# A change to a kernel

A Trainium2 kernel in raw Bass. Each change is traced through the code before it is run; then its result is given, and at the end why.

## The inputs

From the reference program:

~~~python
kernel_name = 'mk_seq_preln_d1_jaxref_r8_be3f04'
_drawn_inputs = setup_inputs
def setup_inputs(seed: int=0):
    np.random.seed(seed)
    _w = jnp.asarray
    def _L0_attn_setup():
        import jax, jax.numpy as jnp
        import numpy as np
        D_INNER, DT_RANK, D_STATE = (256, 64, 16)
        B_SZ, L = (2, 128)
        key = jax.random.key(seed)
        ks = jax.random.split(key, 4)
        x = jax.random.normal(ks[0], (B_SZ, L, D_INNER), dtype=jnp.float32)
        W_xproj = jax.random.normal(ks[1], (DT_RANK + 2 * D_STATE, D_INNER), dtype=jnp.float32) * (1.0 / np.sqrt(D_INNER))
        W_dt = jax.random.normal(ks[2], (D_INNER, DT_RANK), dtype=jnp.float32) * (1.0 / np.sqrt(DT_RANK))
        b_dt = jax.random.normal(ks[3], (D_INNER,), dtype=jnp.float32) * 0.01
        A_log = jnp.log(jnp.broadcast_to(jnp.arange(1, D_STATE + 1, dtype=jnp.float32), (D_INNER, D_STATE)))
        D = jnp.ones((D_INNER,), dtype=jnp.float32)
        return {'x': x, 'W_xproj': W_xproj, 'W_dt': W_dt, 'b_dt': b_dt, 'A_log': A_log, 'D': D}
    _L0_attn_in = _L0_attn_setup()
    def _L0_ffn_setup():
        import jax, jax.numpy as jnp
        import numpy as np
        B, S, D_IN, D_OUT, E = (4, 128, 256, 256, 32)
        MASK_DENSITY = 0.3
        THRESH = 0.5
        key = jax.random.key(seed)
        k_x, k_w, k_m, k_r = jax.random.split(key, 4)
        x = jax.random.normal(k_x, (B, S, D_IN), dtype=jnp.float32)
        bound = np.sqrt(1.0 / D_IN) * np.sqrt(3.0)
        weight = jax.random.uniform(k_w, (D_OUT, D_IN), minval=-bound, maxval=bound, dtype=jnp.float32)
        scale = jnp.ones((D_OUT,), dtype=jnp.float32)
        expert_masks = (jax.random.uniform(k_m, (E, D_OUT, D_IN)) < MASK_DENSITY).astype(jnp.float32)
        router_w = 0.01 * jax.random.normal(k_r, (E, D_IN), dtype=jnp.float32)
        return {'x': x, 'weight': weight, 'scale': scale, 'expert_masks': expert_masks, 'router_w': router_w}
    _L0_ffn_in = _L0_ffn_setup()
    _d = {'L0_attn_x': _L0_attn_in['x'], 'L0_attn_W_xproj': _L0_attn_in['W_xproj'], 'L0_attn_W_dt': _L0_attn_in['W_dt'], 'L0_attn_b_dt': _L0_attn_in['b_dt'], 'L0_attn_A_log': _L0_attn_in['A_log'], 'L0_attn_D': _L0_attn_in['D'], 'L0_ffn_weight': _L0_ffn_in['weight'], 'L0_ffn_scale': _L0_ffn_in['scale'], 'L0_ffn_expert_masks': _L0_ffn_in['expert_masks'], 'L0_ffn_router_w': _L0_ffn_in['router_w']}
    _x0 = _d['L0_attn_x']
    _d['L0_attn_x'] = jax.random.normal(jax.random.fold_in(jax.random.key(seed), 1), (2, 1024, 256), dtype=_x0.dtype)
    del _x0
    return _d
def setup_inputs(seed=0):
    import zlib
    import numpy as np
    out = dict(_drawn_inputs(seed))
    spreads = {'L0_attn_D': (1.0, 0.2), 'L0_ffn_scale': (1.0, 0.2)}
    factors = {'L0_attn_b_dt': 8.0}
    for name, (base, spread) in spreads.items():
        noise = np.random.default_rng([zlib.crc32(name.encode()), seed]).standard_normal(out[name].shape)
        drawn = base * np.exp(spread * noise) if base else spread * noise
        out[name] = jnp.asarray(drawn.astype(out[name].dtype))
    for name, factor in factors.items():
        out[name] = (out[name] * factor).astype(out[name].dtype)
    return out
~~~

## The kernel

This version passes the check below. Parts that the changes do not touch are left out, as marked.

~~~python
import concourse.bass as bass
from concourse import mybir
from contextlib import ExitStack
P = 128
B, L, D = 2, 1024, 256
R, N = 64, 16
E = 32
T = B * L
TB = T // P
LB = L // P
DH = D // P
HC = 512
LH = L // HC
M = 64
TILES = 64
SLOTS = TILES * M
BLOCKS = SLOTS // P
QUADS = TILES // 4
LOADS = QUADS // 2
ROW = 2 * D + 2
RING = 4
GROUPS = B * DH
TURNS = GROUPS * N
MASK_FROM = N + 4
SKIP = 2 * T
EPS = 1e-5
C_ID, C_TRI, C_ONE, C_RE, C_TILE, C_GO, C_TOK, C_END = 0, 128, 256, 384, 416, 480, 992, 1008
def selective_scan_then_routed_ternary_ffn(nc, x, w_xproj, w_dt, b_dt, a_log, d_skip,
# ... lines 29 to 31 left out
    ALU, ACT, AX = mybir.AluOpType, mybir.ActivationFunctionType, mybir.AxisListType
    xs = nc.dram_tensor("sorted_tokens", (SLOTS, ROW), fp32, kind="Internal").ap()
    ctx = ExitStack()
    with ctx:
        def sb(name, shape, dt=fp32):
            return ctx.enter_context(nc.sbuf_tensor(name, shape, dt))
        def sem(name):
            return ctx.enter_context(nc.semaphore(name))
# ... lines 40 to 48 left out
        xnT = sb("xnT", [P, DH, T])
        rows = sb("rows", [P, TB, ROW])
        delta_and_u = rows[:, :, :].rearrange("p t c -> p (t c)")
        delta = delta_and_u[:, 0:DH * T].rearrange("p (h l) -> p h l", h=DH)
        u = delta_and_u[:, DH * T:2 * DH * T].rearrange("p (h l) -> p h l", h=DH)
# ... lines 54 to 88 left out
        before = prod[:, :, :].rearrange(flat)
# ... lines 90 to 95 left out
        bc_mid = early[:, 10 * HC:11 * HC].bitcast(bf16).rearrange("p (c n) -> p c n", c=LH)
        bc_low = early[:, 11 * HC:12 * HC].bitcast(bf16).rearrange("p (c n) -> p c n", c=LH)
        w_neg, w_pos = (early[:, n * HC:(n + 1) * HC].rearrange("p (h i) -> p h i", h=DH) for n in range(12, 14))
        after = dA[:, :, :].rearrange(flat)
        diff, ex, cand, where = (after[:, n * TB * E:(n + 1) * TB * E].rearrange("p (t e) -> p t e", t=TB)
                                 for n in range(4))
        upto = cand.rearrange("p t e -> p (t e)")
        past = after[:, 4 * TB * E:4 * TB * E + TILES * E].rearrange("p (t e) -> p t e", e=E)
        xsT = xn[:, :, :].rearrange("p t d -> p (t d)")[:, 0:2 * 2 * 4 * 3 * M // 2].bitcast(fp16).rearrange(
            "p (j b q t) -> p j b q t", j=2, b=2, q=4)
        xsT_tiles = xsT.rearrange("p j b q (s t) -> p j (b q) s t", t=M)
        y_sb = cb[:, :, :].rearrange("p j (q t d) -> p (j q) t d", t=2, d=D)
        high_low = rows[:, :, 0:D].bitcast(fp16)
        x1 = rows[:, :, D:2 * D]
        top_w, token = rows[:, :, 2 * D], rows[:, :, 2 * D + 1]
        xn2T = prod[:, :, :].rearrange(flat).rearrange("p (h l) -> p h l", h=DH)
        mx = sb("mx", [P, TB])
        se = sb("se", [P, TB])
        spare = route[:, 1, L // 2:L]
        first = sb("first", [P, TB])
        oh = spare[:, 0:TB * E // 2].bitcast(bf16).rearrange("p (t e) -> p t e", t=TB)
        cnt, cnt_t, ntile, incl, base = (spare[:, TB * E // 2 + n * E:TB * E // 2 + (n + 1) * E] for n in range(5))
        cnt, cnt_t = cnt.bitcast(i32), cnt_t.bitcast(i32)
        pos_f = sb("pos_f", [P, TB])
        pos = sb("pos", [P, TB], i32)
        te_f = route[:, 0, L // 2:L // 2 + TILES]
        te = sb("te", [P, TILES], i32)
        no_token = sb("no_token", [P, 8])
        to_token = sb("to_token", [P, 8], i32)
        zero = sb("zero", [P, ROW // 2])
        bank = ctx.enter_context(nc.psum_tensor("bank", [P, 8, HC], fp32))
        yacc = bank[:, 0:2, :].rearrange("p c n -> p (c n)")
        b_ps = [bank[:, 4 - 2 * n:6 - 2 * n, :].rearrange("p c n -> p (c n)") for n in range(2)]
        c_ps = bank[:, 6, :]
        w_ps = bank[:, 7, :]
        rw_ps = w_ps[:, 0:DH * E]
        mask_ps = w_ps[:, 0:DH * D // 2].bitcast(bf16)
        s_x = [sem(f"x_loaded{q}") for q in range(4)]
        s_cst = sem("constants_loaded")
        s_early = sem("early_weights_loaded")
        s_alog = sem("a_log_loaded")
        s_late = sem("late_weights_loaded")
        s_mask = [sem(f"mask_loaded{j}") for j in range(4)]
        s_zero = sem("zeros_ready")
        s_zeroed = sem("sorted_zeroed")
        s_cast = sem("constants_cast")
        s_wq = sem("ternary_ready")
        s_wps = sem("weights_transposed")
        s_wsb = sem("weights_evacuated")
        s_w2 = sem("second_layer_weights_evacuated")
        s_amul = sem("a_exp_ready")
        s_a = sem("a_ready")
        s_ve = sem("variance_ready")
        s_lnv = sem("log_variance_ready")
        s_r0 = sem("rstd_guess")
        s_rstd = sem("rstd_ready")
        s_xn = sem("xn_ready")
        s_xnpool = sem("xn_ready_from_gpsimd")
        s_xnps = sem("xn_transposed")
        s_xnsb = sem("xnT_ready")
        s_xd = sem("projected")
        s_low = sem("xd_ready")
        s_bchi = sem("bc_high_ready")
        s_rest = sem("bc_rest_ready")
        s_bcmid = sem("bc_middle_ready")
        s_bclow = sem("bc_low_ready")
        s_bc3 = sem("bc3_ready")
        s_z = sem("z_ready")
        s_abs = sem("abs_ready")
        s_exp = sem("softplus_exp_ready")
        s_soft = sem("log1p_ready")
        s_delta = sem("delta_ready")
        s_u = sem("u_ready")
        s_diag = sem("diag_ready")
        s_pick = sem("pick_ready")
        s_idbf = sem("bf16_identity_ready")
        s_sign = sem("weight_signs_ready")
        s_dve = sem("dve_step")
        s_bready = sem("b_ready")
        s_cready = sem("c_ready")
        s_cevac = sem("c_evacuated")
        s_da = sem("decay_ready")
        s_bx = sem("bx_ready")
        s_scan = sem("scan_done")
        s_prod = sem("product_ready")
        s_sum = sem("product_summed")
        s_mps = sem("mask_transposed")
        s_wt = sem("mask_evacuated")
        s_wm = sem("expert_weights_ready")
        s_yT = sem("yT_ready")
        s_yps = sem("y_transposed")
        s_x1 = sem("x1_ready")
        s_xn2 = sem("xn2_ready")
        s_hi = sem("high_parts_ready")
        s_lo = sem("low_parts_ready")
        s_x2ps = sem("xn2_transposed")
        s_x2T = sem("xn2T_ready")
        s_logit = sem("logits_ready")
        s_diff = sem("diff_ready")
        s_ex = sem("exp_ready")
        s_oh = sem("onehot_ready")
        s_inblk = sem("ranks_in_expert_ready")
        s_rank = sem("ranks_ready")
        s_pos = sem("positions_ready")
        s_te = sem("tile_experts_ready")
        s_scat = sem("scattered")
        s_xs = [sem(f"sorted_loaded{j}") for j in range(4)]
        s_xs0 = sem("first_quad_loaded")
        s_tps = sem("quad_transposed")
        s_tsb = sem("quad_evacuated")
        s_mm = sem("quad_multiplied")
        s_none = sem("no_token_found")
        s_to = sem("to_token_ready")
        s_ysb = sem("tiles_scaled")
        s_fin = sem("block_finished")
        s_out = [sem(f"quad_sent{f}") for f in range(4)]
        s_pad = sem("padding_zeroed")
        s_topw = sem("softmax_weights_ready")
        x_v = x.rearrange("b (t p) d -> p b t d", p=P)
        out_v = out.rearrange("b l d -> (b l) d")
        EARLY, LATE = 3, 4
        lanes = slice(R, 96)
        PROMPT = 2
        POOLED = TB - 4
        Q4 = TB // 4
        y_bank = (6, 4, 2, 0)
        SOFT_AT = {1: 2, 4: 3, 11: 4, 13: 5, 15: 6, 17: 7}
        DELTA_AT = {2: 2, 5: 3, 12: 4, 14: 5, 16: 6, 18: 7}
        PROJECT_AT = {7: 0, 9: 1}
        HIGH_AT = {8: 0, 10: 1}
        MIDDLE_AT = {11: 0, 13: 1}
        x2_bank = (4, 4, 4, 2)
        xn_bank = (2, 3, 6, 7)
        block = ctx.enter_context(nc.Block())
        @block.sync
        def _(sp):
            for q in range(4):
                sp.dma_start(x_sb[:, 4 * q:4 * q + 4, :], x_v[:, q // 2, 4 * (q % 2):4 * (q % 2) + 4, :]).then_inc(s_x[q], 16)
            sp.dma_start(w_nat[:, :, :], weight.rearrange("(h p) i -> p h i", p=P)).then_inc(s_late, 16)
            sp.dma_start(rw_nat[:, :], router_w).then_inc(s_late, 16)
            sp.dma_start(dsk[:, :], d_skip.rearrange("(h p) -> p h", p=P),
                         allow_slow_non_contiguous=True).then_inc(s_late, 16)
            sp.dma_start(scale_bc[:, :], scale.partition_broadcast(P)).then_inc(s_late, 16)
            sp.wait_ge(s_zero, 1)
            sp.wait_ge(s_scan, 1)
            sp.dma_start(xs.rearrange("(p t) (a c) -> p (t a) c", p=P, a=2),
                         zero[:, :].unsqueeze(1).to_broadcast([P, BLOCKS * 2, ROW // 2])).then_inc(s_zeroed, 16)
            def load_mask(e, j):
                sp.dma_start(mask_sb[:, j, :, :], masks[bass.ds(e, 1), :, :].rearrange("e (h p) i -> p (e h) i", p=P)
                             ).then_inc(s_mask[j], 16)
            for j in range(4):
                load_mask(j, j)
            with sp.Fori(1, E // 4) as i:
                for j in range(4):
                    sp.wait_ge(s_mps, i * 4 + (j - 3))
                    load_mask(i * 4 + j, j)
            xs_v = xs.rearrange("(g t p) c -> g p t c", t=4, p=P)
            sp.wait_ge(s_scat, 16 * TB)
            for g in range(LOADS):
                if g >= 4:
                    sp.wait_ge(s_tps, 2 * g - 6)
                    sp.wait_ge(s_fin, 4 * g - 12)
                if g == 0:
                    sp.dma_start(xs_sb[:, 0, 0:2, :], xs_v[0, :, 0:2, :]).then_inc(s_xs0, 16)
                    sp.dma_start(xs_sb[:, 0, 2:4, :], xs_v[0, :, 2:4, :]).then_inc(s_xs[0], 16)
                else:
                    sp.dma_start(xs_sb[:, g % 4, :, :], xs_v[g]).then_inc(s_xs[g % 4], 16)
        @block.gpsimd
        def _(pool):
            pool.memset(zero[:, :], 0.0).then_inc(s_zero, 1)
            pool.wait_ge(s_late, 16 * LATE)
            pool.wait_ge(s_cst, 16)
            pool.tensor_scalar(w_neg[:, :, :], w_nat[:, :, :], -0.25, None, ALU.is_lt).then_inc(s_sign, 1)
            pool.tensor_scalar(w_pos[:, :, :], w_nat[:, :, :], 0.25, None, ALU.is_gt).then_inc(s_sign, 1)
            pool.wait_ge(s_sign, 2)
            pool.tensor_tensor(w_nat[:, :, :], w_pos[:, :, :], w_neg[:, :, :], ALU.subtract).then_inc(s_wq, 1)
            for dh in range(DH):
                pool.tensor_scalar(diag_d[:, dh, :], ident, dsk[:, dh:dh + 1], None, ALU.mult).then_inc(s_diag, 1)
            pool.wait_ge(s_rstd, 2)
            for t in range(POOLED, TB):
                pool.tensor_scalar(xn[:, t, :], x_sb[:, t, :], mv[:, t, 0:1], rstd[:, t:t + 1],
                                   ALU.subtract, ALU.mult).then_inc(s_xnpool, 1)
            def product(k, j, head=False):
                pool.wait_ge(s_cevac, k * 2 + 2)
                pool.wait_ge(s_scan, k + 1)
                if not head:
                    pool.wait_ge(s_sum, k - 3)
                pool.tensor_tensor(prod[:, j, :], h[:, j, :], cb[:, j % 2, :], ALU.mult).then_inc(s_prod, 1)
            def bc_subtract_high(c):
                pool.wait_ge(s_bchi, c + 1)
                pool.tensor_tensor(bc_rest[lanes, c, :], xd[lanes, c * HC:(c + 1) * HC], bc3[lanes, L + c * HC:L + (c + 1) * HC],
                                   ALU.subtract).then_inc(s_rest, 1)
                pool.wait_ge(s_rest, c + 1)
            def bc_subtract_middle(c):
                pool.wait_ge(s_bcmid, c + 1)
                pool.tensor_tensor(bc_low[lanes, c, :], bc_rest[lanes, c, :], bc_mid[lanes, c, :], ALU.subtract).then_inc(s_bclow, 1)
                pool.wait_ge(s_bclow, c + 1)
            for k in range(N):
                product(k, k % RING, head=(k < RING))
                if k in HIGH_AT or k in MIDDLE_AT:
                    pool.wait_ge(s_prod, k + 1)
                if k in HIGH_AT:
                    bc_subtract_high(HIGH_AT[k])
                if k in MIDDLE_AT:
                    bc_subtract_middle(MIDDLE_AT[k])
            with pool.Fori(N // RING, TURNS // RING) as i:
                for j in range(RING):
                    product(i * RING + j, j)
            for q in range(Q4):
                pool.wait_ge(s_hi, q + 1)
                pool.tensor_tensor(high_low[:, 4 * q:4 * q + 4, D:2 * D], xn[:, 4 * q:4 * q + 4, :],
                                   high_low[:, 4 * q:4 * q + 4, 0:D], ALU.subtract).then_inc(s_lo, 1)
            pool.wait_ge(s_x2ps, Q4)
            pool.wait_ge(s_hi, Q4)
            pool.wait_ge(s_lo, Q4)
            pool.memset(xsT_tiles[:, :, :, 1, :].rearrange("p j a t -> p (j a) t"), 0.0).then_inc(s_pad, 1)
            pool.wait_ge(s_zeroed, 16)
            pool.wait_ge(s_lo, Q4)
            pool.wait_ge(s_topw, 2)
            for t in range(TB):
                if t == 0 or t == PROMPT:
                    pool.wait_ge(s_pos, 1 if t == 0 else 2)
                pool.indirect_dma_start(xs, bass.IndirectOffsetOnAxis(ap=pos[:, t:t + 1], axis=0),
                                        rows[:, t, :], None).then_inc(s_scat, 16)
            for q in range(QUADS):
                f = q % 4
                for blk in range(2):
                    pool.wait_ge(s_fin, q * 2 + (blk + 1))
                    pool.indirect_dma_start(out_v, bass.IndirectOffsetOnAxis(ap=to_token[:, 2 * f + blk:2 * f + blk + 1], axis=0),
                                            y_sb[:, f, blk, :], None, bounds_check=T - 1, oob_is_err=False).then_inc(s_out[f], 16)
            for f in range(4):
                pool.wait_ge(s_out[f], 32 * (QUADS // 4))
        @block.scalar
        def _(act):
            act.dma_start(cst[:, :], consts).then_inc(s_cst, 16)
            act.dma_start(wx_nat[:, :], w_xproj).then_inc(s_early, 16)
            act.dma_start(wd_nat[:, :, :], w_dt.rearrange("(h p) r -> p h r", p=P)).then_inc(s_early, 16)
            act.dma_start(bdt[:, :], b_dt.rearrange("(h p) -> p h", p=P),
                          allow_slow_non_contiguous=True).then_inc(s_early, 16)
            act.dma_start(alog[:, :, :], a_log.rearrange("(h p) n -> p h n", p=P)).then_inc(s_alog, 16)
            act.preload_act_table_set("natural_log_exp_and_others")
            def rstd_guess(n, blocks):
                act.wait_ge(s_ve, n)
                act.activation(lnv[:, blocks], ve[:, blocks], ACT.Ln).then_inc(s_lnv, 1)
                act.wait_ge(s_lnv, n)
                act.activation(r0[:, blocks], lnv[:, blocks], ACT.Exp, scale=-0.5).then_inc(s_r0, 1)
            def xnT_out(b, q, src):
                act.wait_ge(s_xnps, DH * LH * b + q + 1)
                dh, c = q % DH, q // DH
                act.activation(xnT[:, dh, b * L + c * HC:b * L + (c + 1) * HC], src, ACT.Copy).then_inc(s_xnsb, 1)
            def low_out(b, c, src):
                act.wait_ge(s_xd, LH * b + c + 1)
                if b:
                    act.wait_ge(s_z, DH * LH)
                    act.wait_ge(s_bc3, LH)
                act.activation(xd[:, c * HC:(c + 1) * HC], src[0:96, :], ACT.Copy).then_inc(s_low, 1)
            def soft_part(m, src):
                dh = m // 2 % DH
                bias = bdt[:, dh:dh + 1]
                act.wait_ge(s_z, m + 1)
                if m >= 4:
                    act.wait_ge(s_delta, m - 3)
                act.activation(zb[:, m % 4, :], src, ACT.Identity, bias=bias)
                act.activation(soft[:, m % 4, :], src, ACT.Abs, bias=bias).then_inc(s_abs, 1)
                act.wait_ge(s_abs, m + 1)
                act.activation(soft[:, m % 4, :], soft[:, m % 4, :], ACT.Exp, scale=-1.0).then_inc(s_exp, 1)
                act.wait_ge(s_exp, m + 1)
                act.activation(soft[:, m % 4, :], soft[:, m % 4, :], ACT.Ln, bias=1.0).then_inc(s_soft, 1)
            def bc_move(c, part):
                src = (bc_mid, bc_low)[part]
                act.activation(bc3[32 * part:32 * part + 32, L + c * HC:L + (c + 1) * HC], src[lanes, c, :],
                               ACT.Copy).then_inc(s_bc3, 1)
            rstd_guess(1, slice(0, LB))
            wd_ps, wx_ps = bank[0:R, 6, 0:D], bank[:, 6, D:D + DH * 96]
            act.wait_ge(s_wps, 1)
            act.activation(wxT[:, :, :], wx_ps.rearrange("p (h k) -> p h k", h=DH), ACT.Copy).then_inc(s_wsb, 1)
            act.activation(wdT[:, :], wd_ps, ACT.Copy).then_inc(s_wsb, 1)
            for q in range(DH * LH):
                xnT_out(0, q, bank[:, q, :])
            act.wait_ge(s_alog, 16)
            act.activation(a_exp[:, :, :], alog[:, :, :], ACT.Exp).then_inc(s_amul, 1)
            low_out(0, 0, bank[:, 4, :])
            rstd_guess(2, slice(LB, TB))
            low_out(0, 1, bank[:, 5, :])
            for m in range(2):
                soft_part(m, bank[:, m, :])
            for q in range(DH * LH):
                xnT_out(1, q, bank[:, xn_bank[q], :])
            def c_row(k, j, c, head=False):
                if not head and c == 0:
                    act.wait_ge(s_prod, k - 1)
                act.wait_ge(s_cready, k * 2 + (c + 1))
                act.activation(cb[:, j % 2, c * HC:(c + 1) * HC], c_ps, ACT.Copy).then_inc(s_cevac, 1)
            def mask_out(e):
                act.wait_ge(s_mps, e + 1)
                act.activation(wT[:, bass.ds(e, 1), :, :].rearrange("p e h o -> p (e h o)"), mask_ps, ACT.Copy).then_inc(s_wt, 1)
            def decay(g, n, j, k, head=False):
                if not head:
                    act.wait_ge(s_scan, k - 3)
                b, dh = g // DH, g % DH
                act.activation(dA[:, j, :], delta[:, dh, b * L:(b + 1) * L], ACT.Exp,
                               scale=a_neg[:, dh, bass.ds(n, 1)]).then_inc(s_da, 1)
            def y_out(g, c=None):
                act.wait_ge(s_sum, N * (g + 1) if c is None else TURNS + c)
                cols = slice(0, L) if c is None else slice(c * HC, (c + 1) * HC)
                act.activation(yT[:, g // DH, g % DH, cols], yacc[:, cols], ACT.Copy).then_inc(s_yT, 1)
            def turn(g, n, j, k, head=False, mask=None, before=None):
                c_row(k, j, 0, head=head)
                if mask is not None:
                    mask_out(mask)
                if before is not None:
                    before()
                c_row(k, j, 1, head=head)
            act.wait_ge(s_a, 1)
            act.wait_ge(s_delta, 2)
            decay(0, 0, 0, 0, head=True)
            for k in range(N):
                if k + 1 == N:
                    act.wait_ge(s_delta, 4)
                    decay(1, 0, 0, k + 1)
                else:
                    decay(0, k + 1, (k + 1) % RING, k + 1, head=(k + 1 < RING))
                turn(0, k, k % RING, k, head=(k < 2))
                if k in SOFT_AT:
                    soft_part(SOFT_AT[k], w_ps)
                if k in PROJECT_AT:
                    low_out(1, PROJECT_AT[k], w_ps)
            for g in range(1, GROUPS):
                base = g * N
                for n in range(RING):
                    k = base + n
                    decay(g, n + 1, (n + 1) % RING, k + 1)
                    turn(g, n, n, k, mask=k - MASK_FROM if 0 <= k - MASK_FROM < E else None,
                         before=(lambda: y_out(g - 1)) if n == 2 else None)
                    if k in SOFT_AT:
                        soft_part(SOFT_AT[k], w_ps)
# ... lines 432 to 440 left out
                with act.Fori(1, N // RING - 1) as i:
                    for j in range(RING):
                        if j + 1 < RING:
                            decay(g, i * RING + (j + 1), j + 1, i * RING + (base + j + 1))
                        else:
                            decay(g, i * RING + RING, 0, i * RING + (base + RING))
                        turn(g, None, j, i * RING + (base + j), mask=i * RING + (base + j - MASK_FROM) if masked else None)
                for n in range(N - RING, N):
                    k = base + n
                    if n + 1 < N:
                        decay(g, n + 1, (n + 1) % RING, k + 1)
                    elif g + 1 < GROUPS:
                        decay(g + 1, 0, 0, k + 1)
                    turn(g, n, n % RING, k, mask=k - MASK_FROM if masked else None)
            act.activation(ident16[:, :], ident, ACT.Copy).then_inc(s_cast, 1)
            act.activation(tri_bf[:, :], cst[:, C_TRI:C_TRI + P], ACT.Copy).then_inc(s_cast, 1)
# ... lines 457 to 464 left out
            def xn2T_out(q):
                act.wait_ge(s_x2ps, q + 1)
                act.activation(xn2T[:, :, q * HC:(q + 1) * HC], bank[:, x2_bank[q]:x2_bank[q] + 2, :], ACT.Copy).then_inc(s_x2T, 1)
            def high_part(q):
                act.wait_ge(s_xn2, 4 * q + 4)
                act.activation(high_low[:, 4 * q:4 * q + 4, 0:D], xn[:, 4 * q:4 * q + 4, :], ACT.Copy).then_inc(s_hi, 1)
# ... lines 471 to 482 left out
            def quad_out(q, j, head=False):
                act.wait_ge(s_tps, q + 1)
                if not head:
                    act.wait_ge(s_mm, q - 1)
                act.activation(xsT_tiles[:, j, :, 0::2, :], bank[:, j, :].bitcast(fp16).rearrange("p (a s t) -> p a s t", s=2, t=M),
                               ACT.Copy).then_inc(s_tsb, 1)
# ... lines 489 to 495 left out
        def _(dve):
            step = [0]
            def then_next(ins):
                step[0] += 1
                ins.then_inc(s_dve, 1)
                dve.wait_ge(s_dve, step[0])
            def norm_stats(blocks, src=x_sb, between=None):
                for t in range(blocks.start, blocks.stop):
                    if x_wait and t % 4 == 0:
                        dve.wait_ge(s_x[t // 4], 16)
                    last = dve.bn_stats(st[:, t, :], src[:, t, :])
                then_next(last)
                if between is not None:
                    between(0)
                for t in range(blocks.start, blocks.stop):
                    last = dve.bn_aggr(mv[:, t, :], st[:, t, :])
                then_next(last)
                dve.tensor_scalar(ve[:, blocks], mv[:, blocks, 1], EPS, None, ALU.add).then_inc(s_ve, 1)
                if between is not None:
                    between(1)
            def norm_apply(n, blocks, done, src=x_sb, apply=None):
                dve.wait_ge(s_r0, n)
                then_next(dve.tensor_tensor(rr[:, blocks], r0[:, blocks], r0[:, blocks], ALU.mult))
                then_next(dve.tensor_tensor(rt[:, blocks], rr[:, blocks], ve[:, blocks], ALU.mult))
                then_next(dve.tensor_scalar(rr[:, blocks], rt[:, blocks], -0.5, 1.5, ALU.mult, ALU.add))
                dve.tensor_tensor(rstd[:, blocks], rr[:, blocks], r0[:, blocks], ALU.mult).then_inc(s_rstd, 1)
                dve.wait_ge(s_rstd, n)
                for t in range(blocks.start, blocks.stop if apply is None else apply):
                    dve.tensor_scalar(xn[:, t, :], src[:, t, :], mv[:, t, 0:1], rstd[:, t:t + 1],
                                      ALU.subtract, ALU.mult).then_inc(done, 1)
            def bc_parts():
# ... lines 527 to 532 left out
                for n, one in enumerate(steps):
                    for c in range(LH):
                        if n:
                            dve.wait_ge(s_dve, step[0] - 1)
                        else:
                            dve.wait_ge(s_low, c + 1)
                        one(c).then_inc(s_dve, 1)
# ... lines 540 to 543 left out
            def bc_high(c):
                dve.wait_ge(s_low, LH + c + 1)
                dve.tensor_copy(bc3[lanes, L + c * HC:L + (c + 1) * HC], xd[lanes, c * HC:(c + 1) * HC]).then_inc(s_bchi, 1)
            def bc_middle(c):
                dve.wait_ge(s_rest, c + 1)
                dve.tensor_copy(bc_mid[lanes, c, :], bc_rest[lanes, c, :]).then_inc(s_bcmid, 1)
            def delta_u(m):
                b, dh, c = m // 4, m // 2 % DH, m % 2
                cols = slice(b * L + c * HC, b * L + (c + 1) * HC)
                dve.wait_ge(s_soft, m + 1)
                dve.scalar_tensor_tensor(delta[:, dh, cols], zb[:, m % 4, :], 0.0, soft[:, m % 4, :], ALU.max, ALU.add).then_inc(s_delta, 1)
                dve.wait_ge(s_delta, m + 1)
                dve.tensor_tensor(u[:, dh, cols], delta[:, dh, cols], xnT[:, dh, cols], ALU.mult).then_inc(s_u, 1)
            x_wait = True
            norm_stats(slice(0, LB))
            norm_apply(1, slice(0, LB), s_xn)
            dve.wait_ge(s_cst, 16)
            then_next(dve.tensor_tensor(pick[:, :], ident[0:96, 0:32], ident[0:96, 32:64], ALU.add))
            dve.tensor_tensor(pick[:, :], pick[:, :], ident[0:96, 64:96], ALU.add).then_inc(s_pick, 1)
            dve.tensor_copy(ident_bf[:, :], ident).then_inc(s_idbf, 1)
            norm_stats(slice(LB, TB))
            norm_apply(2, slice(LB, TB), s_xn, apply=POOLED)
            dve.wait_ge(s_amul, 1)
            dve.tensor_scalar(a_neg[:, :, :], a_exp[:, :, :], -1.0, None, ALU.mult).then_inc(s_a, 1)
            bc_parts()
            for m in range(2):
                delta_u(m)
            def scan(g, k, j, head=False):
                b, dh = g // DH, g % DH
                dve.wait_ge(s_bready, k + 1)
                dve.tensor_tensor(b_ps[j % 2], b_ps[j % 2], u[:, dh, b * L:(b + 1) * L], ALU.mult).then_inc(s_bx, 1)
                dve.wait_ge(s_bx, k + 1)
                dve.wait_ge(s_da, k + 1)
                if not head:
                    dve.wait_ge(s_prod, k - 3)
                dve.tensor_tensor_scan(h[:, j, :], dA[:, j, :], b_ps[j % 2], 0.0, ALU.mult, ALU.add).then_inc(s_scan, 1)
            dve.wait_ge(s_u, 2)
            for k in range(N):
                scan(0, k, k % RING, head=(k < RING))
                if k in DELTA_AT:
                    delta_u(DELTA_AT[k])
                if k in HIGH_AT:
                    bc_high(HIGH_AT[k])
                if k in MIDDLE_AT:
                    bc_middle(MIDDLE_AT[k])
            dve.wait_ge(s_u, 4)
            for n in range(RING):
                scan(1, N + n, n)
                if N + n in DELTA_AT:
                    delta_u(DELTA_AT[N + n])
            with dve.Fori(1, N // RING) as i:
                for j in range(RING):
                    scan(1, i * RING + (N + j), j)
            dve.wait_ge(s_u, 8)
            for g in range(2, GROUPS):
                with dve.Fori(0, N // RING) as i:
                    for j in range(RING):
                        scan(g, i * RING + (g * N + j), j)
            x_wait = False
            for half in range(2):
                for g in range(2 * half, 2 * half + 2):
                    dve.wait_ge(s_yps, g + 1)
                    four = slice(4 * g, 4 * g + 4)
                    dve.tensor_tensor(x1[:, four, :], bank[:, y_bank[g]:y_bank[g] + 2, :].rearrange("p c (t d) -> p (c t) d", d=D),
                                      x_sb[:, four, :], ALU.add).then_inc(s_x1, 1)
                dve.wait_ge(s_x1, 2 * half + 2)
                norm_stats(slice(half * LB, (half + 1) * LB), x1)
                norm_apply(3 + half, slice(half * LB, (half + 1) * LB), s_xn2, x1)
            for half in range(2):
                t = slice(half * LB, (half + 1) * LB)
                logits = bank[:, 6 + half, 0:LB * E].rearrange("p (t e) -> p t e", e=E)
                from_end = cst[:, C_RE:C_RE + E].unsqueeze(1).to_broadcast([P, LB, E])
                dve.wait_ge(s_logit, half + 1)
                then_next(dve.tensor_reduce(mx[:, t], logits, AX.X, ALU.max))
                dve.tensor_tensor(diff[:, t, :], logits, mx[:, t].unsqueeze(2).to_broadcast([P, LB, E]), ALU.subtract).then_inc(s_diff, 1)
                dve.wait_ge(s_diff, half + 1)
                then_next(dve.scalar_tensor_tensor(cand[:, t, :], diff[:, t, :], 0.0, from_end, ALU.is_equal, ALU.mult))
                then_next(dve.tensor_reduce(first[:, t], cand[:, t, :], AX.X, ALU.max))
                dve.tensor_tensor(oh[:, t, :], from_end, first[:, t].unsqueeze(2).to_broadcast([P, LB, E]), ALU.is_equal).then_inc(s_oh, 1)
            for half in range(2):
                t = slice(half * LB, (half + 1) * LB)
                dve.wait_ge(s_ex, half + 1)
                then_next(dve.tensor_reduce(se[:, t], ex[:, t, :], AX.X, ALU.add))
                dve.reciprocal(top_w[:, t], se[:, t])
                dve.tensor_copy(token[:, t], cst[:, C_TOK + half * LB:C_TOK + (half + 1) * LB]).then_inc(s_topw, 1)
            dve.wait_ge(s_rank, 1)
            then_next(dve.tensor_tensor_scan(upto[:, :], cst[:, C_GO:C_GO + E * TB], bank[:, 6, :], 0.0, ALU.mult, ALU.add))
            then_next(dve.tensor_scalar(cnt[:, :], upto[:, TB - 1::TB], float(M - 1), None, ALU.add))
            dve.tensor_tensor(where[:, :, :], bank[:, 5, :].rearrange("p (t e) -> p t e", e=E),
                              upto[:, :].rearrange("p (e t) -> p t e", e=E), ALU.add).then_inc(s_inblk, 1)
            then_next(dve.tensor_scalar(cnt_t[:, :], cnt[:, :], M.bit_length() - 1, None, ALU.arith_shift_right))
            then_next(dve.tensor_copy(ntile[:, :], cnt_t[:, :]))
            then_next(dve.tensor_tensor_scan(incl[:, :], cst[:, C_ONE:C_ONE + E], ntile[:, :], 0.0, ALU.mult, ALU.add))
            then_next(dve.tensor_tensor(base[:, :], incl[:, :], ntile[:, :], ALU.subtract))
            dve.wait_ge(s_inblk, 1)
            for t in (slice(0, PROMPT), slice(PROMPT, TB)):
                then_next(dve.scalar_tensor_tensor(where[:, t, :], base[:, :].unsqueeze(1).to_broadcast([P, t.stop - t.start, E]),
                                                   float(M), where[:, t, :], ALU.mult, ALU.add))
                then_next(dve.tensor_tensor(where[:, t, :], where[:, t, :], oh[:, t, :], ALU.mult))
                then_next(dve.tensor_reduce(pos_f[:, t], where[:, t, :], AX.X, ALU.add))
                dve.tensor_copy(pos[:, t], pos_f[:, t]).then_inc(s_pos, 1)
            then_next(dve.tensor_tensor(past[:, :, :], incl[:, :].unsqueeze(1).to_broadcast([P, TILES, E]),
                                        cst[:, C_TILE:C_TILE + TILES].unsqueeze(2).to_broadcast([P, TILES, E]), ALU.is_le))
            then_next(dve.tensor_reduce(te_f[:, :], past[:, :, :], AX.X, ALU.add))
            dve.tensor_scalar(te[:, :], te_f[:, :], float(E - 1), None, ALU.min).then_inc(s_te, 1)
            dve.wait_ge(s_wt, E)
            dve.wait_ge(s_w2, 2)
            for e in range(0, E, 8):
                eight = wT[:, e:e + 8, :, :].rearrange("p e h o -> p e (h o)")
                dve.tensor_tensor(eight, eight, wqT[:, :, :].rearrange("p h o -> p (h o)").unsqueeze(1).to_broadcast([P, 8, DH * D]),
                                  ALU.mult).then_inc(s_wm, 1)
            def finish(q, s, times, sent=None):
                f, rows_of = s % 4, xs_sb[:, s // 2, 2 * (s % 2):2 * (s % 2) + 2, :]
                here = slice(2 * f, 2 * f + 2)
                dve.wait_ge(s_xs0 if s == 0 and sent is None else s_xs[s // 2], times)
                if sent is not None:
                    dve.wait_ge(s_out[f], sent)
                dve.tensor_scalar(no_token[:, here], rows_of[:, :, 2 * D + 1], 0.0, float(SKIP), ALU.is_equal, ALU.mult).then_inc(s_none, 1)
                dve.wait_ge(s_mm, q + 1)
                dve.tensor_tensor(y_sb[:, f, :, :], bank[:, 2 + f, :].rearrange("p (t d) -> p t d", t=2),
                                  scale_bc[:, :].unsqueeze(1).to_broadcast([P, 2, D]), ALU.mult).then_inc(s_ysb, 1)
                dve.wait_ge(s_none, q + 1)
                dve.scalar_tensor_tensor(to_token[:, here], no_token[:, here], -1.0, rows_of[:, :, 2 * D + 1],
                                         ALU.add, ALU.add).then_inc(s_to, 1)
                dve.wait_ge(s_ysb, q + 1)
                dve.wait_ge(s_to, q + 1)
                for blk in range(2):
                    dve.scalar_tensor_tensor(y_sb[:, f, blk, :], y_sb[:, f, blk, :], rows_of[:, blk, 2 * D:2 * D + 1],
                                             rows_of[:, blk, D:2 * D], ALU.mult, ALU.add).then_inc(s_fin, 1)
            for s in range(8):
                finish(s, s, 16, sent=32 if s >= 4 else None)
            with dve.Fori(1, QUADS // 8) as i:
                for s in range(8):
                    finish(i * 8 + s, s, i * 16 + 16, sent=i * 64 + 32 * (s // 4))
        @block.tensor
        def _(pe):
            wd_ps, wx_ps = bank[0:R, 6, 0:D], bank[:, 6, D:D + DH * 96]
            pe.wait_ge(s_cst, 16)
            pe.wait_ge(s_early, 16 * EARLY)
            for dh in range(DH):
                pe.transpose(wx_ps[:, 96 * dh:96 * dh + 96], wx_nat[:, dh * P:(dh + 1) * P], ident[0:96, 0:96])
            for dh in range(DH):
                mm = pe.transpose(wd_ps[:, dh * P:(dh + 1) * P], wd_nat[:, dh, :], ident)
            mm.then_inc(s_wps, 1)
            def turn_xn(b, q, dst):
                dh, c = q % DH, q // DH
                for t in range(4):
                    blk = b * LB + 4 * c + t
                    if blk < POOLED:
                        pe.wait_ge(s_xn, blk + 1)
                    else:
                        pe.wait_ge(s_xnpool, blk - POOLED + 1)
                    mm = pe.transpose(dst[:, t * P:(t + 1) * P], xn[:, blk, dh * P:(dh + 1) * P], ident)
                mm.then_inc(s_xnps, 1)
            def project(b, c, dst):
                cols = slice(b * L + c * HC, b * L + (c + 1) * HC)
                pe.wait_ge(s_xnsb, DH * LH * b + DH * (c + 1))
                for dh in range(DH):
                    mm = pe.matmul(dst[0:96, :], wxT[:, dh, :], xnT[:, dh, cols], start=(dh == 0), stop=(dh == DH - 1))
                mm.then_inc(s_xd, 1)
            def delta_in(m, dst):
                b, dh, c = m // 4, m // 2 % DH, m % 2
                pe.wait_ge(s_low, LH * b + c + 1)
                pe.matmul(dst, wdT[:, dh * P:(dh + 1) * P], xd[0:R, c * HC:(c + 1) * HC], start=True, stop=True).then_inc(s_z, 1)
            for q in range(DH * LH):
                turn_xn(0, q, bank[:, q, :])
            pe.wait_ge(s_wsb, 2)
            for c in range(LH):
                project(0, c, bank[:, 4 + c, :])
            pe.wait_ge(s_xnsb, DH * LH)
            for m in range(2):
                delta_in(m, bank[:, m, :])
            def prepare(k):
                if k in SOFT_AT:
                    m = SOFT_AT[k]
                    pe.wait_ge(s_abs, m)
                    pe.wait_ge(s_low, LH if m < 4 else B * LH)
                    delta_in(m, w_ps)
                if k in PROJECT_AT:
                    c = PROJECT_AT[k]
                    pe.wait_ge(s_abs, 4)
                    pe.wait_ge(s_low, LH + c)
                    project(1, c, w_ps)
            pe.wait_ge(s_pick, 1)
            pe.wait_ge(s_idbf, 1)
            pe.wait_ge(s_diag, DH)
            def b_rows(b, n, j, k, head=False):
                if not head:
                    pe.wait_ge(s_scan, k - 1)
                for c in range(LH):
                    cols = slice(b * L + c * HC, b * L + (c + 1) * HC)
                    mm = pe.matmul(b_ps[j % 2][:, c * HC:(c + 1) * HC], pick[:, bass.ds(n, 1)].to_broadcast([96, P]),
                                   bc3[:, cols], start=True, stop=True)
                mm.then_inc(s_bready, 1)
            def c_row(b, n, k, c, head=False):
                cols = slice(b * L + c * HC, b * L + (c + 1) * HC)
                if not (head and c == 0):
                    pe.wait_ge(s_cevac, k * 2 + c)
                pe.matmul(c_ps, pick[:, bass.ds(n + N, 1)].to_broadcast([96, P]), bc3[:, cols],
                          start=True, stop=True).then_inc(s_cready, 1)
            def turn_mask(e, j, times):
                pe.wait_ge(s_mask[j], times)
                pe.wait_ge(s_wt, e)
                for ic in range(DH):
                    for oc in range(DH):
                        mm = pe.transpose(mask_ps[:, ic * D + oc * P:ic * D + (oc + 1) * P],
                                          mask_upper[:, j, oc, ic * P:(ic + 1) * P], ident_bf[:, :])
                mm.then_inc(s_mps, 1)
            def skip_term(g):
                b, dh = g // DH, g % DH
                for c in range(LH):
                    pe.matmul(yacc[:, c * HC:(c + 1) * HC], diag_d[:, dh, :], xnT[:, dh, b * L + c * HC:b * L + (c + 1) * HC],
                              start=True, stop=False, skip_group_check=True)
            def sums(k, j, last=False, apart=False):
                pe.wait_ge(s_prod, k + 1)
                for c in range(LH):
                    mm = pe.matmul(yacc[:, c * HC:(c + 1) * HC], ident, prod[:, j, c * HC:(c + 1) * HC],
                                   start=False, stop=last, skip_group_check=True)
                    if apart and c == 0:
                        mm.then_inc(s_sum, 1)
                mm.then_inc(s_sum, 1)
# ... lines 765 to 824 left out
            def turn_y(g):
                for t in range(4):
                    for dh in range(DH):
                        blk = 4 * g + t
                        mm = pe.transpose(bank[:, y_bank[g] + t // 2, (t % 2) * D + dh * P:(t % 2) * D + (dh + 1) * P],
                                          yT[:, blk // LB, dh, (blk % LB) * P:(blk % LB + 1) * P], ident)
                mm.then_inc(s_yps, 1)
# ... lines 832 to 843 left out
            def keep_clock(n, dst):
                for _ in range(n):
                    pe.matmul(dst, ident16[:, :], wT[:, 0, :, :].rearrange("p h o -> p (h o)"), start=True, stop=True)
            pe.wait_ge(s_cast, 1)
            def turn_xn2(q):
                for t in range(4):
                    pe.wait_ge(s_xn2, 4 * q + t + 1)
                    for dh in range(DH):
                        mm = pe.transpose(bank[:, x2_bank[q] + dh, t * P:(t + 1) * P],
                                          xn[:, 4 * q + t, dh * P:(dh + 1) * P], ident)
                mm.then_inc(s_x2ps, 1)
            def logits(q):
                pe.wait_ge(s_x2T, q + 1)
                for t in range(4 * q, 4 * q + 4):
                    for dh in range(DH):
                        mm = pe.matmul(bank[:, 6 + t // LB, (t % LB) * E:(t % LB + 1) * E], xn2T[:, dh, t * P:(t + 1) * P],
                                       rwT[:, dh, :], start=(dh == 0), stop=(dh == DH - 1))
                return mm
# ... lines 862 to 881 left out
            def turn(q, s, times, head=False):
                j = s % 2
                pe.wait_ge(s_xs0 if s == 0 and head else s_xs[s // 2], times)
                if not head:
                    pe.wait_ge(s_tsb, q - 1)
                tps = bank[:, j, :].bitcast(fp16)
                parts = xs_sb[:, s // 2, 2 * (s % 2):2 * (s % 2) + 2, 0:D].bitcast(fp16)
                for blk in range(2):
                    for part in range(4):
                        at = (4 * blk + part) * P
                        mm = pe.transpose(tps[:, at:at + P], parts[:, blk, part * P:(part + 1) * P], ident16[:, :])
                mm.then_inc(s_tps, 1)
            def experts_of(q):
                _, experts = nc.values_load_multi_w_load_instructions(
                    te[0:1, bass.ds(q * 4, 4)], engines=[mybir.EngineType.PE], min_val=0, max_val=E - 1,
                    skip_runtime_bounds_check_because="VectorE takes the minimum with E - 1, and a count is not negative")
                return experts
            def multiply(q, f, experts, head=False):
                pe.wait_ge(s_tsb, q + 1)
                if not head:
                    pe.wait_ge(s_ysb, q - 3)
                for tile in range(4):
                    blk, odd = tile // 2, tile % 2
                    for part in range(4):
                        mm = pe.matmul(bank[:, 2 + f, blk * D:(blk + 1) * D],
                                       xsT[:, f % 2, blk, part, odd * M:odd * M + P],
                                       wT[:, bass.ds(experts[tile], 1), part % 2, :].rearrange("p e o -> p (e o)"),
                                       start=(odd == 0 and part == 0), stop=(odd == 1 and part == 3))
                mm.then_inc(s_mm, 1)
# ... lines 911 to 922 left out
_INS = ['L0_attn_x', 'L0_attn_W_xproj', 'L0_attn_W_dt', 'L0_attn_b_dt', 'L0_attn_A_log', 'L0_attn_D',
        'L0_ffn_weight', 'L0_ffn_scale', 'L0_ffn_expert_masks', 'L0_ffn_router_w']
def _constants():
    import numpy as np
    c = np.zeros((P, C_END), np.float32)
    c[:, C_ID:C_ID + P] = np.eye(P)
    c[:, C_TRI:C_TRI + P] = np.triu(np.ones((P, P)), 1) - 1
    c[:, C_ONE:C_ONE + P] = 1.0
    c[:, C_RE:C_RE + E] = E - np.arange(E)
    c[:, C_TILE:C_TILE + TILES] = np.arange(TILES)
    c[:, C_GO:C_GO + E * TB] = np.arange(E * TB) % TB > 0
    c[:, C_TOK:C_TOK + TB] = 1 + np.arange(P)[:, None] + P * np.arange(TB)
    return c
def kernel(**inputs):
# ... lines 937 to 942 left out
    for name in _INS + ["constants"]:
        a = _constants() if name == "constants" else _np.ascontiguousarray(inputs[name])
        arrays[f"in_{name}_dram"] = a
        args.append(nc.dram_tensor(f"in_{name}_dram", a.shape, _mybir.dt.from_np(a.dtype), kind="ExternalInput").ap())
    args.append(nc.dram_tensor("out_0_dram", (B, L, D), _mybir.dt.float32, kind="ExternalOutput").ap())
# ... lines 948 to 951 left out
~~~

## The check

Each version is built for the chip and then run in the instruction-level simulator with its race detector on. The run must end, and the outputs must be finite and agree with the reference within bounds. A version can fail by a data race, a semaphore race, a deadlock, NaN or inf, wrong values, a read of memory that it has not written, or a refusal by the build. The simulator fills memory that was never written with NaN and refuses most reads of bytes that still belong to an earlier tile. The race detector takes semaphore waits and drains, with what follows from them, as order. Queue order serves between TensorE's matmuls and transposes, except in the row-tile case below; on another engine it does not order a compute instruction's write after an earlier compute instruction's read, whatever the distance. It also counts as data races, when nothing orders them, two engines on one PSUM bank and 32-partition quadrant, reads included; two matmuls from different row tiles of one tiling mode into one bank and quadrant; and two Pool instructions in which different Q7 cores both read or both write the same 16 partitions, the cores being counted from each operand's start partition. A wait on an engine's compute instruction covers its earlier compute instructions. Most reads of SBUF or PSUM bytes last written under another tensor's name are refused, padding included.

## Change 1, to the kernel above

~~~diff
--- before.py
+++ after.py
@@ -198,7 +198,8 @@
         s_rank = sem("ranks_ready")
         s_pos = sem("positions_ready")
         s_te = sem("tile_experts_ready")
-        s_scat = sem("scattered")
+        s_scat = sem("most_rows_scattered")
+        s_scat_rest = sem("last_rows_scattered")
         s_xs = [sem(f"sorted_loaded{j}") for j in range(4)]
         s_xs0 = sem("first_quad_loaded")
         s_tps = sem("quad_transposed")
@@ -216,6 +217,7 @@
         EARLY, LATE = 3, 4
         lanes = slice(R, 96)
         PROMPT = 2
+        EARLY_SCATTERS = TB - 4
         POOLED = TB - 4
         Q4 = TB // 4
         y_bank = (6, 4, 2, 0)
@@ -250,7 +252,8 @@
                     sp.wait_ge(s_mps, i * 4 + (j - 3))
                     load_mask(i * 4 + j, j)
             xs_v = xs.rearrange("(g t p) c -> g p t c", t=4, p=P)
-            sp.wait_ge(s_scat, 16 * TB)
+            sp.wait_ge(s_scat, 16 * EARLY_SCATTERS)
+            sp.wait_ge(s_scat_rest, 16 * (TB - EARLY_SCATTERS))
             for g in range(LOADS):
                 if g >= 4:
                     sp.wait_ge(s_tps, 2 * g - 6)
@@ -316,7 +319,7 @@
                 if t == 0 or t == PROMPT:
                     pool.wait_ge(s_pos, 1 if t == 0 else 2)
                 pool.indirect_dma_start(xs, bass.IndirectOffsetOnAxis(ap=pos[:, t:t + 1], axis=0),
-                                        rows[:, t, :], None).then_inc(s_scat, 16)
+                                        rows[:, t, :], None).then_inc(s_scat if t < EARLY_SCATTERS else s_scat_rest, 16)
             for q in range(QUADS):
                 f = q % 4
                 for blk in range(2):
@@ -648,6 +651,7 @@
             dve.tensor_scalar(te[:, :], te_f[:, :], float(E - 1), None, ALU.min).then_inc(s_te, 1)
             dve.wait_ge(s_wt, E)
             dve.wait_ge(s_w2, 2)
+            dve.wait_ge(s_scat, 16 * EARLY_SCATTERS)
             for e in range(0, E, 8):
                 eight = wT[:, e:e + 8, :, :].rearrange("p e h o -> p e (h o)")
                 dve.tensor_tensor(eight, eight, wqT[:, :, :].rearrange("p h o -> p (h o)").unsqueeze(1).to_broadcast([P, 8, DH * D]),
~~~

### Trace

1. The diff, hunk by hunk.
   - Semaphores: `s_scat` is renamed "most_rows_scattered", and `s_scat_rest` is new.
   - Constants: `EARLY_SCATTERS = TB - 4`. With TB = 2048/128 = 16 this is 12.
   - SP: one wait `s_scat >= 16 * TB` (256) becomes `s_scat >= 192` plus `s_scat_rest >= 64`.
   - Pool: the scatter of block t increments `s_scat` for t < 12, otherwise `s_scat_rest`.
   - VectorE: a new `dve.wait_ge(s_scat, 192)` after `s_wt` and `s_w2`, before the four `s_wm` multiplies.
   - No buffer, bank, shape or index changes.

2. Counts. The Pool loop is `for t in range(TB)`. At t = 0 it adds 16 to `s_scat`, reaching 16; at t = 5 it reaches 96; at t = 11 it reaches 192. At t = 12 the target switches, and `s_scat_rest` reaches 16, then 64 at t = 15. Both thresholds equal the full total of their semaphore, and neither loop sits in a `Fori`.

3. Can different increments meet a wait early? The Trainium skill's DMA page says that several DMAs sharing one semaphore can mix their increments, so an intermediate value does not say which bytes have landed. 192 is everything that `s_scat` ever receives, so it needs all twelve DMAs complete. 64 likewise needs all four of the others. No partial threshold is used on either semaphore, so the mixing has nothing to act on.

4. Is SP's first read of `xs` still ordered after all sixteen scatters? `sp.dma_start(xs_sb[:, 0, 0:2, :], xs_v[0, ...])` follows both waits on the same queue. The first wait covers t = 0..11 and the second t = 12..15. DMA completion is not FIFO, but both waits are present. The zero fill of `xs` is ahead of the scatters through `pool.wait_ge(s_zeroed, 16)`. SP's writes into `xs_sb` also inherit whatever Pool waited for before issuing the scatters, the same set as before, with `s_x2ps`, `s_lo`, `s_topw` and `s_pos` 2 among them.

5. Can the new VectorE wait close a cycle? The twelve early scatters need the following.
   - `s_pos` 1 for t = 0 and 1, and 2 from t = 2. VectorE produces both in the `for t in (slice(0, PROMPT), ...)` loop, ahead of the new wait.
   - `s_topw` 2, from VectorE's softmax loop, also earlier.
   - `s_lo` 4, from Pool itself, which needs `s_hi` from ScalarE, which needs `s_xn2` up to 16 from VectorE's `norm_apply`. All are earlier.
   - `s_x2ps` 4, from `turn_xn2` on TensorE, which needs `s_xn2` up to 16.
   - `s_zeroed` 16, from SP after `s_zero` and `s_scan` 1, before the mask loads.

   None of these needs `s_wm`, `s_none`, `s_fin` or anything VectorE issues later.

6. Could TensorE be held on `s_wm` before it supplies something a scatter needs? The last TensorE products that feed the scatters are the transposes behind `s_x2ps`, the logits, and the ranks behind `s_rank`. VectorE has already passed `dve.wait_ge(s_rank, 1)` before it can issue `s_pos`, so those are finished when the new wait is reached. Pool's next waits, on `s_fin`, come after the sixteenth scatter in its program, so they cannot hold back the first twelve.

7. Does SP stop progressing? SP waits for `s_scat_rest` 64. Pool issues t = 12..15 without any wait beyond `s_pos` 2. Those DMAs do not depend on VectorE passing its wait. The `s_xs0` load then follows, and `finish` on VectorE comes after the multiplies, which resume once 192 is reached.

8. Does the delay disturb data? The multiplies update `wT` in place, after `s_wt` 32. TensorE's `keep_clock` reads `wT[:, 0, :, :]`, and delaying the later write removes no wait. Its ordering with the multiply is in lines partly left out; an extra VectorE wait can only add order. The scatter sources `rows[:, t, :]` and `pos[:, t:t + 1]` get no new writer.

9. Builder matters. `EARLY_SCATTERS` is defined before the block functions that use it. The conditional inside `then_inc(...)` parses as the semaphore argument, with 16 as the amount, which suits a DMA. One extra semaphore joins about a hundred in the printed list, against the 256 on the core, of which some are reserved. SBUF and PSUM do not grow.

10. Would an unseen use of `s_scat` at 256 hang? The omitted ranges are described as untouched by the changes, and every printed use has been converted. No printed line still asks `s_scat` for more than 192.

11. Weighing. The riskiest access is SP's first load from `xs`, closed by the pair of full-total waits. The riskiest wait is the new VectorE one, closed by `s_pos` 2 and `s_topw` 2 preceding it in VectorE's own program. It keeps the multiplies away from Pool's descriptor generation for the first twelve scatters and alters only timing. The forecast is a pass, with the unseen lines as the residual doubt.

Verdict before the run: it passes the check (chance of passing: 95 in 100).

### Result

The version passed the check. It also gave the right result on a Trainium2 chip.

## Why change 1 passed

A near version failed with a semaphore race:

~~~text
SemaphoreRace: DVE (I-1897) waits for semaphore $174 scattered >= 192, which can be met by Pool (I-295) (incremented it to 16), Pool (I-298) (incremented it to 32), Pool (I-302) (incremented it to 48), Pool (I-305) (incremented it to 64), Pool (I-308) (incremented it to 80), Pool (I-311) (incremented it to 96), Pool (I-314) (incremented it to 112), Pool (I-317) (incremented it to 128), Pool (I-320) (incremented it to 144), Pool (I-323) (incremented it to 160), Pool (I-326) (incremented it to 176), Pool (I-329) (incremented it to 192) and also by Pool (I-308) (incremented it to 80), Pool (I-311) (incremented it to 96), Pool (I-314) (incremented it to 112), Pool (I-317) (incremented it to 128) [cut]
~~~

From that version to this one:

~~~diff
--- before.py
+++ after.py
@@ -199,5 +199,6 @@
         s_pos = sem("positions_ready")
         s_te = sem("tile_experts_ready")
-        s_scat = sem("scattered")
+        s_scat = sem("most_rows_scattered")
+        s_scat_rest = sem("last_rows_scattered")
         s_xs = [sem(f"sorted_loaded{j}") for j in range(4)]
         s_xs0 = sem("first_quad_loaded")
@@ -217,4 +218,5 @@
         lanes = slice(R, 96)
         PROMPT = 2
+        EARLY_SCATTERS = TB - 4
         POOLED = TB - 4
         Q4 = TB // 4
@@ -251,5 +253,6 @@
                     load_mask(i * 4 + j, j)
             xs_v = xs.rearrange("(g t p) c -> g p t c", t=4, p=P)
-            sp.wait_ge(s_scat, 16 * TB)
+            sp.wait_ge(s_scat, 16 * EARLY_SCATTERS)
+            sp.wait_ge(s_scat_rest, 16 * (TB - EARLY_SCATTERS))
             for g in range(LOADS):
                 if g >= 4:
@@ -317,5 +320,5 @@
                     pool.wait_ge(s_pos, 1 if t == 0 else 2)
                 pool.indirect_dma_start(xs, bass.IndirectOffsetOnAxis(ap=pos[:, t:t + 1], axis=0),
-                                        rows[:, t, :], None).then_inc(s_scat, 16)
+                                        rows[:, t, :], None).then_inc(s_scat if t < EARLY_SCATTERS else s_scat_rest, 16)
             for q in range(QUADS):
                 f = q % 4
@@ -649,5 +652,5 @@
             dve.wait_ge(s_wt, E)
             dve.wait_ge(s_w2, 2)
-            dve.wait_ge(s_scat, 16 * (TB - 4))
+            dve.wait_ge(s_scat, 16 * EARLY_SCATTERS)
             for e in range(0, E, 8):
                 eight = wT[:, e:e + 8, :, :].rearrange("p e h o -> p e (h o)")
~~~

The place where this change could most easily break is the new `dve.wait_ge(s_scat, 16 * EARLY_SCATTERS)`: VectorE wants to know that the first 12 of 16 scatters have landed. It holds because `.then_inc(s_scat if t < EARLY_SCATTERS else s_scat_rest, 16)` gives `s_scat` exactly 12 increments of 16, 192 in all. The wait asks for that full total, so only one set of DMAs can meet it. The last four count on `s_scat_rest`, whose full total is 64, and SP waits for both before reading `xs`.

In the near version all 16 scatters incremented "scattered", up to 256, while VectorE waited for 192. Pool issues scatters 12 to 15 with nothing that waits for the earlier ones, so later completions can fill the count. The message says so: 192 can be met by the twelve from I-295 to I-329, "and also by" a set whose printed part begins at I-308 and so leaves out I-295. The rest of that set is cut; likely it ends with the last four scatters.

The deciding rule is in the message, and the Trainium skill's DMA page gives the ground: DMAs in flight that share a semaphore fill each other's counts, and completion is not in issue order.

The trace in hindsight. The forecast was right. Step 3 decided it: 192 is everything that `s_scat` receives, so no partial threshold is left; step 2 supplied the counts and step 4 the pair of waits on SP. Recounted: 12 × 16 = 192, 4 × 16 = 64, and t = 5 gives 96. Steps 8 and 10 leaned on left-out lines, for the ordering of `keep_clock` against the multiplies and for an unseen wait on `s_scat`; the simulator pass settles both for the check, and the separate chip run gave the right result.

To carry over. When a wait is added for only some of the DMAs that share a semaphore, check whether later ones can be in flight and fill the count; the wait is sound here because its threshold is the full total of a semaphore that only those DMAs increment.
